# Attention output buffer divided per query half, with the output-projection steps rescheduled

A Trainium2 kernel in Tile, reviewed for correctness before it was run.

## The reference

~~~python
import numpy as np
import jax
import jax.numpy as jnp
def _softmax(x, axis=-1):
    return jax.nn.softmax(x, axis=axis)
def _gelu(x):
    return jax.nn.gelu(x, approximate=True)
def _silu(x):
    return jax.nn.silu(x)
def _sigmoid(x):
    return jax.nn.sigmoid(x)
def _layernorm(x, axis=-1, eps=1e-05):
    m = jnp.mean(x, axis=axis, keepdims=True)
    v = jnp.var(x, axis=axis, keepdims=True)
    return (x - m) / jnp.sqrt(v + eps)
def _scatter_add(tgt, idx, src, axis=0):
    return tgt.at[idx].add(src)
def _segment_sum(src, seg, n):
    return jax.ops.segment_sum(src, seg, n)
kernel_name = 'mk_recurrent_d1_jaxref_r8_1856e0'
def setup_inputs(seed: int=0):
    np.random.seed(seed)
    _w = jnp.asarray
    def _L0_attn_setup():
        import math
        import jax, jax.numpy as jnp
        import numpy as np
        N_HEADS = 32
        ALIBI_BIAS_MAX = 8
        def _alibi_slopes(n_heads, alibi_bias_max=8):
            _n = 2 ** math.ceil(math.log2(n_heads))
            m = jnp.arange(1, _n + 1, dtype=jnp.float32) * (alibi_bias_max / _n)
            slopes = 1.0 / jnp.power(2.0, m)
            if _n != n_heads:
                slopes = jnp.concatenate([slopes[1::2], slopes[::2]])[:n_heads]
            return slopes
        key = jax.random.key(seed)
        k1, k2, k3 = jax.random.split(key, 3)
        B, S, D = (1, 256, 512)
        x = jax.random.normal(k1, (B, S, D), dtype=jnp.float32)
        w_qkv = jax.random.normal(k2, (3 * D, D), dtype=jnp.float32) * 0.02
        b_qkv = jnp.zeros((3 * D,), dtype=jnp.float32)
        w_out = jax.random.normal(k3, (D, D), dtype=jnp.float32) * 0.02
        b_out = jnp.zeros((D,), dtype=jnp.float32)
        return {'x': x, 'w_qkv': w_qkv, 'b_qkv': b_qkv, 'w_out': w_out, 'b_out': b_out}
    _L0_attn_in = _L0_attn_setup()
    def _L0_ffn_setup():
        import jax, jax.numpy as jnp
        import numpy as np
        _TRIPLES = [(1, 2, 3), (1, 4, 5), (1, 7, 6), (2, 4, 6), (2, 5, 7), (3, 4, 7), (3, 6, 5)]
        def _oct_struct():
            S = np.zeros((8, 8, 8), np.float32)
            S[0, 0, 0] = 1.0
            for i in range(1, 8):
                S[0, i, i] = 1.0
                S[i, 0, i] = 1.0
                S[i, i, 0] = -1.0
            for a, b, c in _TRIPLES:
                for x, y, z in ((a, b, c), (b, c, a), (c, a, b)):
                    S[x, y, z] = 1.0
                    S[y, x, z] = -1.0
            return jnp.asarray(S)
        S_OCT = _oct_struct()
        N_EMBD = 512
        HIDDEN = 1366
        def ternary_dequant(W):
            scale = jnp.mean(jnp.abs(W))
            Wq = scale * jnp.clip(jnp.round(W / scale), -1.0, 1.0)
            return W + jax.lax.stop_gradient(Wq - W)
        def oct_ternary_linear(xp, W):
            Wq = ternary_dequant(W)
            M = jnp.einsum('jik,jod->koid', S_OCT, Wq)
            return jnp.einsum('...id,koid->...ko', xp, M)
        key = jax.random.key(seed)
        k1, k2, k3, k4 = jax.random.split(key, 4)
        B, T = (2, 256)
        d8, h8 = (N_EMBD // 8, HIDDEN // 8)
        std_in = 1.0 / np.sqrt(N_EMBD)
        std_h = 1.0 / np.sqrt(HIDDEN)
        return {'x': jax.random.normal(k1, (B, T, N_EMBD), jnp.float32), 'w_gate': jax.random.normal(k2, (8, h8, d8), jnp.float32) * std_in, 'w_up': jax.random.normal(k3, (8, h8, d8), jnp.float32) * std_in, 'w_down': jax.random.normal(k4, (8, d8, h8), jnp.float32) * std_h}
    _L0_ffn_in = _L0_ffn_setup()
    _d = {'L0_attn_x': _L0_attn_in['x'], 'L0_attn_w_qkv': _L0_attn_in['w_qkv'], 'L0_attn_b_qkv': _L0_attn_in['b_qkv'], 'L0_attn_w_out': _L0_attn_in['w_out'], 'L0_attn_b_out': _L0_attn_in['b_out'], 'L0_ffn_w_gate': _L0_ffn_in['w_gate'], 'L0_ffn_w_up': _L0_ffn_in['w_up'], 'L0_ffn_w_down': _L0_ffn_in['w_down']}
    _x0 = _d['L0_attn_x']
    _d['L0_attn_x'] = jax.random.normal(jax.random.fold_in(jax.random.key(seed), 1), (2, 1024, 512), dtype=_x0.dtype)
    del _x0
    return _d
def reference(L0_attn_x, L0_attn_w_qkv, L0_attn_b_qkv, L0_attn_w_out, L0_attn_b_out, L0_ffn_w_gate, L0_ffn_w_up, L0_ffn_w_down):
    def _L0_attn_ref(x, w_qkv, b_qkv, w_out, b_out):
        import math
        import jax, jax.numpy as jnp
        import numpy as np
        N_HEADS = 32
        ALIBI_BIAS_MAX = 8
        def _alibi_slopes(n_heads, alibi_bias_max=8):
            _n = 2 ** math.ceil(math.log2(n_heads))
            m = jnp.arange(1, _n + 1, dtype=jnp.float32) * (alibi_bias_max / _n)
            slopes = 1.0 / jnp.power(2.0, m)
            if _n != n_heads:
                slopes = jnp.concatenate([slopes[1::2], slopes[::2]])[:n_heads]
            return slopes
        B, S, D = x.shape
        H = N_HEADS
        hd = D // H
        qkv = jnp.einsum('bsd,od->bso', x, w_qkv) + b_qkv
        q, k, v = jnp.split(qkv, 3, axis=-1)
        q = q.reshape(B, S, H, hd)
        k = k.reshape(B, S, H, hd)
        v = v.reshape(B, S, H, hd)
        scale = 1.0 / math.sqrt(hd)
        scores = jnp.einsum('bqhd,bkhd->bhqk', q, k) * scale
        slopes = _alibi_slopes(H, ALIBI_BIAS_MAX)
        positions = jnp.arange(1 - S, 1, dtype=jnp.float32)
        alibi = slopes[:, None] * positions[None, :]
        scores = scores + alibi[None, :, None, :]
        causal = jnp.arange(S)[:, None] >= jnp.arange(S)[None, :]
        scores = jnp.where(causal[None, None, :, :], scores, jnp.float32(-1000000000.0))
        attn = jax.nn.softmax(scores, axis=-1)
        out = jnp.einsum('bhqk,bkhd->bqhd', attn, v).reshape(B, S, D)
        return jnp.einsum('bsd,od->bso', out, w_out) + b_out
    def _L0_ffn_ref(x, w_gate, w_up, w_down):
        import jax, jax.numpy as jnp
        import numpy as np
        _TRIPLES = [(1, 2, 3), (1, 4, 5), (1, 7, 6), (2, 4, 6), (2, 5, 7), (3, 4, 7), (3, 6, 5)]
        def _oct_struct():
            S = np.zeros((8, 8, 8), np.float32)
            S[0, 0, 0] = 1.0
            for i in range(1, 8):
                S[0, i, i] = 1.0
                S[i, 0, i] = 1.0
                S[i, i, 0] = -1.0
            for a, b, c in _TRIPLES:
                for x, y, z in ((a, b, c), (b, c, a), (c, a, b)):
                    S[x, y, z] = 1.0
                    S[y, x, z] = -1.0
            return jnp.asarray(S)
        S_OCT = _oct_struct()
        N_EMBD = 512
        HIDDEN = 1366
        def ternary_dequant(W):
            scale = jnp.mean(jnp.abs(W))
            Wq = scale * jnp.clip(jnp.round(W / scale), -1.0, 1.0)
            return W + jax.lax.stop_gradient(Wq - W)
        def oct_ternary_linear(xp, W):
            Wq = ternary_dequant(W)
            M = jnp.einsum('jik,jod->koid', S_OCT, Wq)
            return jnp.einsum('...id,koid->...ko', xp, M)
        B, T, D = x.shape
        xp = x.reshape(B, T, 8, D // 8)
        gate = oct_ternary_linear(xp, w_gate).reshape(B, T, -1)
        up = oct_ternary_linear(xp, w_up).reshape(B, T, -1)
        h = jax.nn.silu(gate) * up
        hp = h.reshape(B, T, 8, h.shape[-1] // 8)
        out = oct_ternary_linear(hp, w_down).reshape(B, T, D)
        return out
    x = L0_attn_x
    xn = _layernorm(x, axis=-1)
    s = _L0_attn_ref(xn, L0_attn_w_qkv, L0_attn_b_qkv, L0_attn_w_out, L0_attn_b_out)
    g = _silu(_L0_ffn_ref(xn, L0_ffn_w_gate, L0_ffn_w_up, L0_ffn_w_down))
    x = x + s * g
    return x
_drawn_inputs = setup_inputs
def setup_inputs(seed=0):
    import zlib
    import numpy as np
    out = dict(_drawn_inputs(seed))
    spreads = {'L0_attn_b_qkv': (0.0, 0.8), 'L0_attn_b_out': (0.0, 0.8)}
    factors = {'L0_attn_w_qkv': 8.0,
     'L0_attn_w_out': 8.0,
     'L0_ffn_w_gate': 5.778,
     'L0_ffn_w_up': 5.581,
     'L0_ffn_w_down': 5.571}
    for name, (base, spread) in spreads.items():
        noise = np.random.default_rng([zlib.crc32(name.encode()), seed]).standard_normal(out[name].shape)
        drawn = base * np.exp(spread * noise) if base else spread * noise
        out[name] = jnp.asarray(drawn.astype(out[name].dtype))
    for name, factor in factors.items():
        out[name] = (out[name] * factor).astype(out[name].dtype)
    return out
~~~

## The kernel before

This version deadlocked:

~~~text
DeadlockException: Deadlock detected!
Tile o_1_6738 (needed by I-6746, InstTensorTensor from kernel.py::516) is waiting for a slot of tag 'o' of pool 'op' (bufs=1); all of that tag's slots are held by o_0_2829.
Tile wq_1_3_8239 (needed by I-8240, InstTensorCopy from kernel.py::286) is waiting for a slot of tag 'wq' of pool 'wqp' (bufs=1); all of that tag's slots are held by wq_1_2_7228.
Tile pot_0_4_7107 (needed by I-7108, InstMatmult from kernel.py::548) is waiting for a slot of tag 'm' of pool 'ps_m' (bufs=2); all of that tag's slots are held by pt_1_0_0_6739, pt_1_0_1_7082.
Tile xr_4_7348 (needed by I-7349, InstDMACopy from kernel.py::562) is waiting for a slot of tag 'xr' of pool 'wk' (bufs=1); all of that tag's slots are held by xr_3_7114.
Tile gi_4_7350 (needed by I-7351, InstDMACopy from kernel.py::564) is waiting for a slot of tag 'ga' of pool 'wk' (bufs=1); all of that tag's slots are held by gi_3_7116.
Tile rm_1_2_1_7813 (needed by I-7814, InstTensorCopy from kernel.py::438) is waiting for a slot of tag 'rm' of pool 'wk' (bufs=2); all of that tag's slots are held by rm_1_1_1_7255, rm_1_2_0_7520.
If the tiles on a line above must be live at the same time, raise bufs= for their tag or give some of them another tag.
  line 688, in kernel: with tile.TileContext(nc) as tc:
~~~

~~~python
from contextlib import ExitStack
import numpy as np
import concourse.bass as bass
import concourse.tile as tile
from concourse import mybir
from concourse.masks import make_identity
from concourse._compat import with_exitstack
F32 = mybir.dt.float32
F32R = mybir.dt.float32r
BF16 = mybir.dt.bfloat16
AF = mybir.ActivationFunctionType
ALU = mybir.AluOpType
AX = mybir.AxisListType
PSUM = bass.MemoryType.PSUM
DRAM = bass.MemoryType.DRAM
P = 128
B, S, D = 2, 1024, 512
NT = B * S
H, HD = 32, 16
NG = H // 4
KD = D // P
C8, H8 = D // 8, 170
HID = 8 * H8
NM = (HID + P - 1) // P
EPS = 1e-5
BIG = 1e30
ROW_M, ROW_A = 16, 17
NR = 68
_TRIPLES = [(1, 2, 3), (1, 4, 5), (1, 7, 6), (2, 4, 6), (2, 5, 7), (3, 4, 7), (3, 6, 5)]
def octonion_terms():
    s = {(0, 0, 0): 1.0}
    for i in range(1, 8):
        s[0, i, i] = 1.0
        s[i, 0, i] = 1.0
        s[i, i, 0] = -1.0
    for a, b, c in _TRIPLES:
        for x, y, z in ((a, b, c), (b, c, a), (c, a, b)):
            s[x, y, z] = 1.0
            s[y, x, z] = -1.0
    terms = {}
    for (j, i, k), sign in s.items():
        assert (i, k) not in terms
        terms[i, k] = (j, sign)
    assert len(terms) == 64
    return terms
TERMS = octonion_terms()
@with_exitstack
def kernel_body(
    ctx: ExitStack,
    tc: tile.TileContext,
    x: bass.AP,
    wqk: bass.AP,
    wv: bass.AP,
    wo: bass.AP,
    bqk: bass.AP,
    bv: bass.AP,
    bo: bass.AP,
    wg: bass.AP,
    wu: bass.AP,
    wd: bass.AP,
    cmask: bass.AP,
    calibi: bass.AP,
    conehot: bass.AP,
    csel: bass.AP,
    out: bass.AP,
):
    nc = tc.nc
    const = ctx.enter_context(tc.tile_pool(name="const", bufs=1))
    ident = const.tile([P, P], F32, name="ident")
    make_identity(nc, ident)
    ones = const.tile([64, P], F32, name="ones")
    nc.gpsimd.memset(ones, 1.0)
    eps = const.tile([P, 1], F32, name="eps")
    nc.gpsimd.memset(eps, EPS)
    xnT = const.tile([P, KD, NT], F32, name="xnT")
    dram = ctx.enter_context(tc.tile_pool(name="dram", bufs=1, space=DRAM))
    gate = dram.tile([NT // P, P, D], F32, name="gate")
    with ExitStack() as ff:
        wpool = ff.enter_context(tc.tile_pool(name="ffw", bufs=1))
        mg = wpool.tile([P, KD, HID], F32R, name="mg")
        mu = wpool.tile([P, KD, HID], F32R, name="mu")
        md = wpool.tile([P, NM, D], F32R, name="md")
        scale = {n: wpool.tile([P, 3], F32, name=f"sc_{n}") for n in "gud"}
        copies = [0]
        def signed_copy(dst, src, sign):
            n = copies[0] % 4
            copies[0] += 1
            if n == 1:
                nc.scalar.mul(dst, src, sign)
            elif n == 3:
                nc.gpsimd.tensor_scalar_mul(dst, src, sign)
            else:
                nc.vector.tensor_scalar_mul(dst, src, sign)
        with tc.tile_pool(name="prep", bufs=2) as prep, tc.tile_pool(
            name="xin", bufs=6
        ) as xin, tc.tile_pool(name="nat", bufs=1) as natp, tc.tile_pool(
            name="ps_tr", bufs=3, space=PSUM
        ) as ps_tr, tc.tile_pool(name="ps_sum", bufs=2, space=PSUM) as ps_sum:
            def load_weight(src, name):
                w = prep.tile([P, HID], F32, tag="w", name=f"w_{name}", bufs=3)
                nc.scalar.dma_start(out=w[0:64, :], in_=src)
                nc.scalar.dma_start(out=w[64:128, :], in_=src)
                return w
            def ternary(w, name):
                part = prep.tile([64, 1], F32, tag="part", name=f"part_{name}")
                nc.vector.tensor_reduce(
                    part, w[0:64, :], AX.X, ALU.add, apply_absolute_value=True
                )
                tot = ps_sum.tile([P, 1], F32, tag="tot", name=f"tot_{name}")
                nc.tensor.matmul(tot, lhsT=ones, rhs=part, start=True, stop=True)
                sc = scale[name]
                n = 1.0 / (64 * HID)
                nc.vector.tensor_scalar_mul(sc[:, 0:1], tot, n)
                nc.vector.tensor_scalar_mul(sc[:, 1:2], sc[:, 0:1], 0.5)
                nc.vector.tensor_scalar_mul(sc[:, 2:3], sc[:, 0:1], -0.5)
                q = prep.tile([P, HID], F32, tag="q", name=f"q_{name}")
                nc.vector.tensor_scalar(q, w, sc[:, 2:3], None, ALU.is_lt)
                nc.vector.scalar_tensor_tensor(w, w, sc[:, 1:2], q, ALU.is_gt, ALU.subtract)
            def expand_in(w, m):
                for kt in range(KD):
                    for k in range(8):
                        for r in range(2):
                            j, sign = TERMS[2 * kt + r, k]
                            signed_copy(
                                m[r * 64 : (r + 1) * 64, kt, k * H8 : (k + 1) * H8],
                                w[r * 64 : (r + 1) * 64, j * H8 : (j + 1) * H8],
                                sign,
                            )
            def expand_down(w):
                nat = natp.tile([P, 4, HID], F32, name="nat")
                for kp in range(4):
                    for r in range(2):
                        for i in range(8):
                            j, sign = TERMS[i, 2 * kp + r]
                            signed_copy(
                                nat[r * 64 : (r + 1) * 64, kp, i * H8 : (i + 1) * H8],
                                w[r * 64 : (r + 1) * 64, j * H8 : (j + 1) * H8],
                                sign,
                            )
                for mt in range(NM):
                    fs = min(P, HID - mt * P)
                    pt = ps_tr.tile([P, 512], F32, tag="tr", name=f"ptd_{mt}")
                    for kp in range(4):
                        nc.tensor.transpose(
                            pt[:fs, kp * P : (kp + 1) * P],
                            nat[:, kp, mt * P : mt * P + fs],
                            ident,
                        )
                    nc.scalar.copy(md[:fs, mt, :], pt[:fs, :])
            def layer_norm(t):
                xt = xin.tile([P, D], F32, tag="xt", name=f"xt_{t}")
                nc.sync.dma_start(out=xt, in_=x[t * P : (t + 1) * P, :])
                st = prep.tile([P, 6], F32, tag="st", name=f"st_{t}")
                nc.vector.bn_stats(st, xt)
                mv = prep.tile([P, 2], F32, tag="mv", name=f"mv_{t}")
                nc.vector.bn_aggr(mv, st)
                sd = prep.tile([P, 1], F32, tag="sd", name=f"sd_{t}")
                nc.scalar.activation(sd, mv[:, 1:2], AF.Sqrt, bias=eps)
                rs = prep.tile([P, 1], F32, tag="rs", name=f"rs_{t}")
                nc.vector.reciprocal(rs, sd)
                xn = xin.tile([P, D], F32, tag="xn", name=f"xn_{t}", bufs=3)
                nc.vector.tensor_scalar(xn, xt, mv[:, 0:1], rs, ALU.subtract, ALU.mult)
                pt = ps_tr.tile([P, KD, P], F32, tag="tr", name=f"ptx_{t}")
                for c in range(KD):
                    nc.tensor.transpose(pt[:, c, :], xn[:, c * P : (c + 1) * P], ident)
                nc.scalar.copy(xnT[:, :, t * P : (t + 1) * P], pt)
            al_dram = dram.tile([2, H, S], F32, name="al_dram")
            al = natp.tile([H, S], F32, tag="al", name="al")
            nc.scalar.dma_start(out=al, in_=calibi)
            al2 = natp.tile([H, 2, S], F32R, tag="al2", name="al2")
            nc.vector.tensor_copy(al2[:, 0, :], al)
            nc.vector.tensor_tensor(al2[:, 1, :], al, al2[:, 0, :].bitcast(F32), ALU.subtract)
            for n in range(2):
                nc.sync.dma_start(out=al_dram[n], in_=al2[:, n, :].bitcast(F32))
            wgt = load_weight(wg, "g")
            wut = load_weight(wu, "u")
            wdt = load_weight(wd, "d")
            for t in range(4):
                layer_norm(t)
            ternary(wgt, "g")
            ternary(wut, "u")
            expand_in(wgt, mg)
            expand_in(wut, mu)
            for t in range(4, NT // P):
                layer_norm(t)
            ternary(wdt, "d")
            expand_down(wdt)
        with tc.tile_pool(name="xs", bufs=2) as xs, tc.tile_pool(
            name="hid", bufs=3
        ) as hid, tc.tile_pool(name="ps_g", bufs=2, space=PSUM) as ps_g, tc.tile_pool(
            name="ps_u", bufs=2, space=PSUM
        ) as ps_u, tc.tile_pool(name="ps_d", bufs=1, space=PSUM) as ps_d:
            NB = NT // 512
            halves, downs = {}, {}
            def split(tb):
                src = xnT[:, :, tb * 512 : (tb + 1) * 512]
                xh = xs.tile([P, KD, 512], F32R, tag="xh", name=f"xh_{tb}")
                xl = xs.tile([P, KD, 512], F32R, tag="xl", name=f"xl_{tb}")
                nc.gpsimd.tensor_copy(xh, src)
                nc.vector.tensor_tensor(xl, src, xh, ALU.subtract)
                halves[tb] = (xh, xl)
            def gate_up(tb, mt):
                fs = min(P, HID - mt * P)
                rows = slice(mt * P, mt * P + fs)
                pg = ps_g.tile([P, 512], F32, tag="pg", name=f"pg_{tb}_{mt}")
                pu = ps_u.tile([P, 512], F32, tag="pu", name=f"pu_{tb}_{mt}")
                for ps, m in ((pg, mg), (pu, mu)):
                    for kt in range(KD):
                        for n, part in enumerate(halves[tb]):
                            nc.tensor.matmul(
                                ps[:fs, :],
                                lhsT=m[:, kt, rows],
                                rhs=part[:, kt, :],
                                start=(kt == 0 and n == 0),
                                stop=(kt == KD - 1 and n == 1),
                            )
                sg = hid.tile([P, 512], F32, tag="sg", name=f"sg_{tb}_{mt}")
                nc.scalar.activation(sg[:fs, :], pg[:fs, :], AF.Silu, scale=scale["g"][:fs, 0:1])
                h = hid.tile([P, 512], F32, tag="h", name=f"h_{tb}_{mt}")
                nc.vector.scalar_tensor_tensor(
                    h[:fs, :], pu[:fs, :], scale["u"][:fs, 0:1], sg[:fs, :], ALU.mult, ALU.mult
                )
                hh = hid.tile([P, 512], F32R, tag="hh", name=f"hh_{tb}_{mt}")
                hl = hid.tile([P, 512], F32R, tag="hl", name=f"hl_{tb}_{mt}")
                nc.scalar.copy(hh[:fs, :], h[:fs, :])
                nc.gpsimd.tensor_tensor(hl[:fs, :], h[:fs, :], hh[:fs, :], ALU.subtract)
                downs[tb, mt] = (hh, hl)
            def down(tb, mt):
                fs = min(P, HID - mt * P)
                if mt == 0:
                    downs[tb] = [
                        ps_d.tile([P, 512], F32, tag=f"pd{st}", name=f"pd_{tb}_{st}")
                        for st in range(4)
                    ]
                parts = downs.pop((tb, mt))
                for st, pd in enumerate(downs[tb]):
                    for n, part in enumerate(parts):
                        nc.tensor.matmul(
                            pd,
                            lhsT=part[:fs, st * P : (st + 1) * P],
                            rhs=md[:fs, mt, :],
                            start=(mt == 0 and n == 0),
                            stop=(mt == NM - 1 and n == 1),
                        )
                if mt == NM - 1:
                    for st, pd in enumerate(downs[tb]):
                        ga = hid.tile([P, 512], F32, tag="ga", name=f"ga_{tb}_{st}", bufs=2)
                        nc.scalar.activation(ga, pd, AF.Silu, scale=scale["d"][:, 0:1])
                        nc.sync.dma_start(out=gate[tb * 4 + st], in_=ga)
            split(0)
            work = [(tb, mt) for tb in range(NB) for mt in range(NM)]
            for n, (tb, mt) in enumerate(work):
                if mt == 4 and tb + 1 < NB:
                    split(tb + 1)
                gate_up(tb, mt)
                if n:
                    down(*work[n - 1])
            down(*work[-1])
    aw = ctx.enter_context(tc.tile_pool(name="aw", bufs=1))
    wqp = ctx.enter_context(tc.tile_pool(name="wqp", bufs=1))
    stg = ctx.enter_context(tc.tile_pool(name="stg", bufs=2))
    vp = ctx.enter_context(tc.tile_pool(name="vp", bufs=2))
    pp = ctx.enter_context(tc.tile_pool(name="pp", bufs=2))
    op = ctx.enter_context(tc.tile_pool(name="op", bufs=1))
    wk = ctx.enter_context(tc.tile_pool(name="wk", bufs=2))
    spill = ctx.enter_context(tc.tile_pool(name="spill", bufs=2, space=DRAM))
    ps_e = ctx.enter_context(tc.tile_pool(name="ps_e", bufs=3, space=PSUM))
    ps_x = ctx.enter_context(tc.tile_pool(name="ps_x", bufs=2, space=PSUM))
    ps_o = ctx.enter_context(tc.tile_pool(name="ps_o", bufs=1, space=PSUM))
    ps_m = ctx.enter_context(tc.tile_pool(name="ps_m", bufs=2, space=PSUM))
    NP = NG // 2
    VC = HD + 1
    wq_raw, wq_tiles = {}, {}
    def load_wq(gp):
        t = wqp.tile([P, 2, KD, 2, 4, 32], F32, tag="wqr", name=f"wqr_{gp[0]}_{gp[1]}")
        for n in range(2):
            nc.sync.dma_start(
                out=t[:, n].rearrange("p k w h e -> p (k w h e)"), in_=wqk[2 * gp[1] + n]
            )
        wq_raw[gp] = t
    def compact_wq(gp):
        t = wq_raw.pop(gp)
        w = wqp.tile([P, KD, 2, P], F32, tag="wq", name=f"wq_{gp[0]}_{gp[1]}")
        for n in range(2):
            for k in range(KD):
                nc.gpsimd.tensor_copy(
                    w[:, k, :, n * 64 : (n + 1) * 64].rearrange("p w (h d) -> p w h d", d=HD),
                    t[:, n, k, :, :, 0:HD],
                )
        wq_tiles[gp] = w
    wv_sb = aw.tile([P, KD, D], F32, name="wv_sb")
    nc.scalar.dma_start(out=wv_sb, in_=wv.rearrange("(k p) n -> p k n", p=P))
    load_wq((0, 0))
    bqk_sb = aw.tile([P, 2, NP], F32, name="bqk_sb")
    for n in range(2):
        for i in range(4):
            nc.scalar.dma_start(
                out=bqk_sb[n * 64 + i * HD : n * 64 + (i + 1) * HD, :, :],
                in_=bqk[i * 32 : i * 32 + HD, :].rearrange(
                    "d (w g n) -> d w g n", w=2, n=2
                )[:, :, :, n],
            )
    bv_sb = aw.tile([P, D], F32, name="bv_sb")
    nc.sync.dma_start(out=bv_sb, in_=bv.partition_broadcast(P))
    mask = aw.tile([P, 512], F32, name="mask")
    nc.scalar.dma_start(out=mask, in_=cmask)
    bo_sb = aw.tile([P, D], F32, name="bo_sb")
    nc.sync.dma_start(out=bo_sb, in_=bo.partition_broadcast(P))
    wo_sb = aw.tile([P, KD, D], F32, name="wo_sb")
    nc.scalar.dma_start(out=wo_sb, in_=wo.rearrange("(k p) n -> p k n", p=P))
    q_stack, k_stack = [], []
    for n in range(2):
        q = aw.tile([P, 4, S], F32R, name=f"q_stack{n}")
        nc.gpsimd.memset(q[64:66].bitcast(F32), 1.0)
        q_stack.append(q)
        k = aw.tile([P, 4, S], F32R, name=f"k_stack{n}")
        nc.gpsimd.memset(k[64:68].bitcast(F32), -1.0)
        k_stack.append(k)
    v_tiles, o_tiles, parts = {}, {}, {}
    def v_steps(b, hh):
        def clear():
            v = vp.tile([P, 8, 16 * VC + 16], F32, tag="v", name=f"v_{b}_{hh}")
            v_tiles[b, hh] = v
            nc.gpsimd.memset(v, 1.0)
        def project(kt):
            v = v_tiles[b, hh]
            ps = ps_m.tile([P, 512], F32, tag="m", name=f"pv_{b}_{hh}_{kt}")
            for c in range(KD):
                nc.tensor.matmul(
                    ps[:, 0:256],
                    lhsT=xnT[:, c, b * S + kt * P : b * S + (kt + 1) * P],
                    rhs=wv_sb[:, c, hh * 256 : (hh + 1) * 256],
                    start=(c == 0),
                    stop=(c == KD - 1),
                )
            nc.vector.tensor_tensor(
                v[:, kt, 0 : 16 * VC].rearrange("p (h e) -> p h e", e=VC)[:, :, 0:HD],
                ps[:, 0:256].rearrange("p (h d) -> p h d", d=HD),
                bv_sb[:, hh * 256 : (hh + 1) * 256].rearrange("p (h d) -> p h d", d=HD),
                ALU.add,
            )
        return [clear] + [lambda kt=kt: project(kt) for kt in range(8)]
    def qk_steps(b, gp):
        def project(which, c):
            if which == 0 and c == 0:
                compact_wq((b, gp))
                parts[b, gp] = [
                    spill.tile([2, P, S], F32, tag=f"sp{w}", name=f"sp_{b}_{gp}_{w}")
                    for w in range(2)
                ]
                n = b * NP + gp + 1
                if n < B * NP:
                    load_wq((n // NP, n % NP))
            w = wq_tiles[b, gp]
            ps = ps_m.tile([P, 512], F32, tag="m", name=f"pqk_{b}_{gp}_{which}_{c}")
            for kt in range(KD):
                nc.tensor.matmul(
                    ps,
                    lhsT=w[:, kt, which, :],
                    rhs=xnT[:, kt, b * S + c * 512 : b * S + (c + 1) * 512],
                    start=(kt == 0),
                    stop=(kt == KD - 1),
                )
            bias = bqk_sb[:, which, gp : gp + 1]
            st = stg.tile([P, 2, 512], F32R, tag="st", name=f"st_{b}_{gp}_{which}_{c}")
            nc.scalar.activation(st[:, 0, :], ps, AF.Identity, bias=bias)
            nc.vector.scalar_tensor_tensor(
                st[:, 1, :], ps, bias, st[:, 0, :].bitcast(F32), ALU.add, ALU.subtract
            )
            nc.sync.dma_start(
                out=parts[b, gp][which][:, :, c * 512 : (c + 1) * 512].rearrange(
                    "l p n -> p l n"
                ),
                in_=st.bitcast(F32),
            )
        return [lambda w=w, c=c: project(w, c) for w in range(2) for c in range(2)]
    def fill_steps(b, g):
        n = (b * NG + g) % 2
        def step():
            q, k = parts[b, g // 2]
            lo = (g % 2) * 64
            def heads(t, l):
                return t[l, lo : lo + 64, :].rearrange("(h d) n -> d h n", d=HD)
            for r in range(4):
                rows = slice(r * HD, (r + 1) * HD)
                nc.sync.dma_start(out=q_stack[n][rows].bitcast(F32), in_=heads(q, r // 2))
                nc.sync.dma_start(out=k_stack[n][rows].bitcast(F32), in_=heads(k, r % 2))
            nc.sync.dma_start(
                out=k_stack[n][64:66].bitcast(F32), in_=al_dram[:, 4 * g : 4 * g + 4, :]
            )
        return [step]
    def max_steps(b, g, qc):
        q, k = q_stack[(b * NG + g) % 2], k_stack[(b * NG + g) % 2]
        tiles = {}
        def begin():
            tiles["mx"] = wk.tile([P, 4, 4], F32, tag="mx", name=f"mx_{b}_{g}_{qc}")
            tiles["part"] = wk.tile([P, 16], F32, tag="part", name=f"mp_{b}_{g}_{qc}")
        def step(tl, i, c):
            if (tl, i, c) == (0, 0, 0):
                begin()
            t = 4 * qc + tl
            n = 512 if c < qc else (tl + 1) * P
            ps = ps_x.tile([P, 512], F32, tag="x", name=f"s1_{b}_{g}_{t}_{c}_{i}")
            nc.tensor.matmul(
                ps[:, :n],
                lhsT=q[0:66, i, t * P : (t + 1) * P],
                rhs=k[0:66, i, c * 512 : c * 512 + n],
                start=True,
                stop=True,
            )
            pm = tiles["part"][:, tl * 4 + i : tl * 4 + i + 1]
            if c < qc:
                nc.vector.tensor_reduce(pm, ps, AX.X, ALU.max)
                return
            scr = wk.tile([P, 512], F32, tag="scr", name=f"scr_{b}_{g}_{t}_{i}", bufs=1)
            nc.vector.tensor_tensor_reduce(
                out=scr[:, :n],
                in0=ps[:, :n],
                in1=mask[:, 512 - n : 512],
                scale=1.0,
                scalar=pm if qc else -3.0e38,
                op0=ALU.add,
                op1=ALU.max,
                accum_out=tiles["mx"][:, tl, i : i + 1],
            )
        return [
            lambda tl=tl, i=i, c=c: step(tl, i, c)
            for tl in range(4)
            for c in range(qc + 1)
            for i in range(4)
        ], tiles
    def place_steps(b, g, qc, tiles):
        q = q_stack[(b * NG + g) % 2]
        def split():
            mx = tiles["mx"]
            rm = wk.tile([P, 4, 4, 2], F32, tag="rm", name=f"rm_{b}_{g}_{qc}")
            tiles["rm"] = rm
            nc.vector.tensor_copy(rm[:, :, :, 0].bitcast(F32R), mx)
            nc.vector.tensor_tensor(rm[:, :, :, 1], mx, rm[:, :, :, 0], ALU.subtract)
        def turn():
            ps = ps_m.tile([P, 512], F32, tag="m", name=f"pm_{b}_{g}_{qc}")
            for tl in range(4):
                nc.tensor.transpose(
                    ps[0:8, tl * P : (tl + 1) * P],
                    tiles["rm"][:, tl].rearrange("p h l -> p (h l)"),
                    ident,
                )
            mr = wk.tile([8, 512], F32R, tag="mr", name=f"mr_{b}_{g}_{qc}")
            nc.scalar.copy(mr, ps[0:8, :])
            for i in range(4):
                nc.sync.dma_start(
                    out=q[66:68, i, qc * 512 : (qc + 1) * 512].bitcast(F32),
                    in_=mr[2 * i : 2 * i + 2, :].bitcast(F32),
                )
        return split, turn
    def attend_steps(b, g, qc, late):
        n = (b * NG + g) % 2
        q, k = q_stack[n], k_stack[n]
        last = 4 * qc + 3
        tiles = {}
        def scores(kt, i):
            if i == 0:
                tiles[kt] = pp.tile([P, 4, 512], F32, tag="p", name=f"p_{b}_{g}_{qc}_{kt}")
            n0 = max(0, kt * P - qc * 512)
            w = 512 - n0
            ps = ps_e.tile([P, 512], F32, tag="e", name=f"s2_{b}_{g}_{qc}_{kt}_{i}")
            nc.tensor.matmul(
                ps[:, :w],
                lhsT=k[0:NR, i, kt * P : (kt + 1) * P],
                rhs=q[0:NR, i, qc * 512 + n0 : (qc + 1) * 512],
                start=True,
                stop=True,
            )
            nc.scalar.activation(tiles[kt][:, i, :w], ps[:, :w], AF.Exp, scale=0.25)
        def causal(kt):
            nc.gpsimd.affine_select(
                out=tiles[kt][:, :, 0:P],
                in_=tiles[kt][:, :, 0:P],
                pattern=[[0, 4], [1, P]],
                compare_op=ALU.is_ge,
                fill=0.0,
                base=0,
                channel_multiplier=-1,
            )
        def values(kt):
            if kt == 0:
                tiles["po"] = ps_o.tile([P, 512], F32, tag="po", name=f"po_{b}_{g}_{qc}")
            n0 = max(0, kt * P - qc * 512)
            v = v_tiles[b, g // 4]
            pr = tiles.pop(kt)
            for i in range(4):
                h = (g % 4) * 4 + i
                nc.tensor.matmul(
                    tiles["po"][32 * i : 32 * i + 32, n0:512],
                    lhsT=v[:, kt, h * VC : h * VC + 32],
                    rhs=pr[:, i, : 512 - n0],
                    start=(kt == 0),
                    stop=(kt == last),
                )
        def copy_out():
            posb = wk.tile([P, 512], F32, tag="posb", name=f"posb_{b}_{g}_{qc}", bufs=1)
            nc.scalar.copy(posb, tiles["po"])
            tiles["posb"] = posb
        def normalise():
            if (g, qc) == (0, 0):
                o_tiles[b] = op.tile([P, S // P, D], F32, tag="o", name=f"o_{b}")
            pt = ps_m.tile([P, 4, 4, 32], F32, tag="m", name=f"pt_{b}_{g}_{qc}")
            for tl in range(4):
                nc.tensor.transpose(
                    pt[:, tl, :, :].rearrange("p h e -> p (h e)"),
                    tiles["posb"][:, tl * P : (tl + 1) * P],
                    ident,
                )
            rl = wk.tile([P, 4, 4, 1], F32, tag="rl", name=f"rl_{b}_{g}_{qc}")
            nc.vector.reciprocal(rl, pt[:, :, :, HD : HD + 1])
            nc.vector.tensor_tensor(
                o_tiles[b][:, 4 * qc : 4 * qc + 4, g * 64 : (g + 1) * 64].rearrange(
                    "p t (h d) -> p t h d", d=HD
                ),
                pt[:, :, :, 0:HD],
                rl.to_broadcast([P, 4, 4, HD]),
                ALU.mult,
            )
        def drain():
            steps, late[:] = list(late), []
            for s in steps:
                s()
        steps = []
        for kt in range(last + 1):
            for i in range(4):
                steps.append(lambda kt=kt, i=i: scores(kt, i))
            if kt >= 4 * qc:
                steps.append(lambda kt=kt: causal(kt))
            if kt == 0:
                steps.append(drain)
            else:
                steps.append(lambda kt=kt: values(kt - 1))
        def leave():
            late.append(lambda: values(last))
            late.append(copy_out)
            late.append(normalise)
        return steps + [leave]
    def out_steps(b):
        turned = {}
        def turn(t):
            pt = ps_m.tile([P, 512], F32, tag="m", name=f"pot_{b}_{t}")
            for c in range(KD):
                nc.tensor.transpose(
                    pt[:, c * P : (c + 1) * P], o_tiles[b][:, t, c * P : (c + 1) * P], ident
                )
            oT = wk.tile([P, KD, P], F32, tag="oT", name=f"oT_{b}_{t}")
            nc.scalar.copy(oT.rearrange("p c q -> p (c q)"), pt)
            turned[t] = oT
        def step(t):
            if t == 0:
                turn(0)
            if t + 1 < S // P:
                turn(t + 1)
            oT = turned.pop(t)
            n = b * (S // P) + t
            xt = wk.tile([P, D], F32, tag="xr", name=f"xr_{n}", bufs=1)
            nc.sync.dma_start(out=xt, in_=x[n * P : (n + 1) * P, :])
            ga = wk.tile([P, D], F32, tag="ga", name=f"gi_{n}", bufs=1)
            nc.sync.dma_start(out=ga, in_=gate[n])
            ps = ps_m.tile([P, 512], F32, tag="m", name=f"pout_{n}")
            for c in range(KD):
                nc.tensor.matmul(
                    ps,
                    lhsT=oT[:, c, :],
                    rhs=wo_sb[:, c, :],
                    start=(c == 0),
                    stop=(c == KD - 1),
                )
            y = wk.tile([P, D], F32, tag="y", name=f"y_{n}", bufs=1)
            nc.vector.tensor_tensor(y, ps, bo_sb, ALU.add)
            nc.gpsimd.tensor_tensor(y, y, ga, ALU.mult)
            nc.gpsimd.tensor_tensor(y, y, xt, ALU.add)
            nc.sync.dma_start(out=out[n * P : (n + 1) * P, :], in_=y)
        return [lambda t=t: step(t) for t in range(S // P)]
    def merge(*lists):
        keyed = []
        for n, (steps, end) in enumerate(lists):
            for k, s in enumerate(steps):
                keyed.append(((k + 0.5) / len(steps) * end, n, k, s))
        for _, _, _, s in sorted(keyed, key=lambda e: e[:3]):
            s()
    units = [(b, g, qc) for b in range(B) for g in range(NG) for qc in range(2)]
    NU = len(units)
    fillers = {u: [] for u in range(-1, NU)}
    def spread(steps, first, last):
        first, last = max(first, -1), max(last, -1)
        for k, s in enumerate(steps):
            fillers[first + k * (last - first + 1) // len(steps)].append(s)
    for b in range(B):
        for hh in range(2):
            u = b * 2 * NG + hh * NG
            spread(v_steps(b, hh), u - 8, u - 1)
        for gp in range(NP):
            u = b * 2 * NG + 4 * gp
            spread(qk_steps(b, gp), u - 6, u - 3)
        for g in range(NG):
            u = 2 * (b * NG + g)
            spread(fill_steps(b, g), u - 2, u - 2)
        if b + 1 < B:
            u = (b + 1) * 2 * NG
            spread(out_steps(b), u + 1, u + 4)
    for s in fillers[-1]:
        s()
    late = []
    m, tiles = max_steps(*units[0])
    for s in m:
        s()
    for s in place_steps(*units[0], tiles):
        s()
    for u in range(NU):
        m, place = [], ()
        if u + 1 < NU:
            m, tiles = max_steps(*units[u + 1])
            split, turn = place_steps(*units[u + 1], tiles)
            place = (split, lambda: None, lambda: None, turn)
        merge(
            (attend_steps(*units[u], late), 1.0),
            (m + list(place), 0.8),
            (fillers[u], 1.0),
        )
    for s in late:
        s()
    for s in out_steps(B - 1):
        s()
def _constants():
    m = np.arange(1, H + 1, dtype=np.float32) * np.float32(8 / H)
    slopes = (np.float32(1.0) / np.power(np.float32(2.0), m)).astype(np.float32)
    pos = np.arange(1 - S, 1, dtype=np.float32)
    alibi = np.float32(4.0) * (slopes[:, None] * pos[None, :])
    onehot = np.zeros((H, NG, P), np.float32)
    for h in range(H):
        onehot[h, h // 4, 32 * (h % 4) + ROW_A] = 1.0
    mask = np.where(
        np.arange(512)[None, :] - 384 > np.arange(P)[:, None], np.float32(-BIG), np.float32(0.0)
    ).astype(np.float32)
    sel = np.zeros((P, 2, 4, HD), np.float32)
    for i in range(4):
        sel[32 * i + HD, 0, i, :] = 1.0
        for d in range(HD):
            sel[32 * i + d, 1, i, d] = 1.0
    return {
        "cmask": mask,
        "calibi": alibi.astype(np.float32),
        "conehot": onehot.reshape(H, NG * P),
        "csel": sel.reshape(P, 128),
    }
def _layout(i):
    a = {k: np.asarray(v) for k, v in i.items()}
    w, bias = a["L0_attn_w_qkv"], a["L0_attn_b_qkv"]
    wqk = np.zeros((NG, P, KD, 2, 4, 32), w.dtype)
    wqk[..., :HD] = w[: 2 * D].reshape(2, NG, 4, HD, KD, P).transpose(1, 5, 4, 0, 2, 3)
    bqk = np.zeros((4, 32, 2, NG), bias.dtype)
    bqk[:, :HD] = bias[: 2 * D].reshape(2, NG, 4, HD).transpose(2, 3, 0, 1)
    bqk[:, ROW_A, 0, :] = 1.0
    bqk[:, ROW_M, 1, :] = -1.0
    return {
        "x": a["L0_attn_x"].reshape(NT, D),
        "wqk": wqk.reshape(NG, P, KD * 2 * P),
        "wv": w[2 * D :].T,
        "wo": a["L0_attn_w_out"].T,
        "bqk": bqk.reshape(P, 2 * NG),
        "bv": bias[2 * D :],
        "bo": a["L0_attn_b_out"],
        "wg": a["L0_ffn_w_gate"].transpose(2, 0, 1).reshape(C8, HID),
        "wu": a["L0_ffn_w_up"].transpose(2, 0, 1).reshape(C8, HID),
        "wd": a["L0_ffn_w_down"].transpose(1, 0, 2).reshape(C8, HID),
        **_constants(),
    }
def kernel(**inputs):
    import concourse.bacc as bacc
    from concourse.bass_utils import run_bass_kernel_spmd as run
    nc = bacc.Bacc("TRN2", target_bir_lowering=False, num_devices=1)
    arrays, args = {}, []
    for name, v in _layout(inputs).items():
        v = np.ascontiguousarray(v)
        arrays[f"in_{name}_dram"] = v
        args.append(
            nc.dram_tensor(
                f"in_{name}_dram", v.shape, mybir.dt.from_np(v.dtype), kind="ExternalInput"
            ).ap()
        )
    args.append(nc.dram_tensor("out_0_dram", (NT, D), F32, kind="ExternalOutput").ap())
    with tile.TileContext(nc) as tc:
        kernel_body(tc, *args)
    r = run(nc, [arrays], core_ids=[0])
    return r.results[0]["out_0_dram"].reshape(B, S, D)
~~~

## The change

The normalised attention output of a batch used to be one `[P, 8, D]` tile in a single slot, and batch 1 could not start its tile while batch 0 was still being projected. The tile is now kept per query half, `o_tiles[b, qc]` of shape `[P, 4, D]`, in two slots that take the same SBUF as before. The output-projection steps of a batch start in that batch's last unit and run over the next two, so that each half is read out before the next batch claims its slot. Steps that would fall after the last unit go into `tail`, which runs once the final `late` work is done.

~~~diff
--- before.py
+++ after.py
@@ -260,9 +260,9 @@
     wqp = ctx.enter_context(tc.tile_pool(name="wqp", bufs=1))
     stg = ctx.enter_context(tc.tile_pool(name="stg", bufs=2))
     vp = ctx.enter_context(tc.tile_pool(name="vp", bufs=2))
     pp = ctx.enter_context(tc.tile_pool(name="pp", bufs=2))
-    op = ctx.enter_context(tc.tile_pool(name="op", bufs=1))
+    op = ctx.enter_context(tc.tile_pool(name="op", bufs=2))
     wk = ctx.enter_context(tc.tile_pool(name="wk", bufs=2))
     spill = ctx.enter_context(tc.tile_pool(name="spill", bufs=2, space=DRAM))
     ps_e = ctx.enter_context(tc.tile_pool(name="ps_e", bufs=3, space=PSUM))
     ps_x = ctx.enter_context(tc.tile_pool(name="ps_x", bufs=2, space=PSUM))
@@ -501,10 +501,10 @@
             posb = wk.tile([P, 512], F32, tag="posb", name=f"posb_{b}_{g}_{qc}", bufs=1)
             nc.scalar.copy(posb, tiles["po"])
             tiles["posb"] = posb
         def normalise():
-            if (g, qc) == (0, 0):
-                o_tiles[b] = op.tile([P, S // P, D], F32, tag="o", name=f"o_{b}")
+            if g == 0:
+                o_tiles[b, qc] = op.tile([P, 4, D], F32, tag="o", name=f"o_{b}_{qc}")
             pt = ps_m.tile([P, 4, 4, 32], F32, tag="m", name=f"pt_{b}_{g}_{qc}")
             for tl in range(4):
                 nc.tensor.transpose(
                     pt[:, tl, :, :].rearrange("p h e -> p (h e)"),
@@ -513,9 +513,9 @@
                 )
             rl = wk.tile([P, 4, 4, 1], F32, tag="rl", name=f"rl_{b}_{g}_{qc}")
             nc.vector.reciprocal(rl, pt[:, :, :, HD : HD + 1])
             nc.vector.tensor_tensor(
-                o_tiles[b][:, 4 * qc : 4 * qc + 4, g * 64 : (g + 1) * 64].rearrange(
+                o_tiles[b, qc][:, :, g * 64 : (g + 1) * 64].rearrange(
                     "p t (h d) -> p t h d", d=HD
                 ),
                 pt[:, :, :, 0:HD],
                 rl.to_broadcast([P, 4, 4, HD]),
@@ -545,9 +545,11 @@
         def turn(t):
             pt = ps_m.tile([P, 512], F32, tag="m", name=f"pot_{b}_{t}")
             for c in range(KD):
                 nc.tensor.transpose(
-                    pt[:, c * P : (c + 1) * P], o_tiles[b][:, t, c * P : (c + 1) * P], ident
+                    pt[:, c * P : (c + 1) * P],
+                    o_tiles[b, t // 4][:, t % 4, c * P : (c + 1) * P],
+                    ident,
                 )
             oT = wk.tile([P, KD, P], F32, tag="oT", name=f"oT_{b}_{t}")
             nc.scalar.copy(oT.rearrange("p c q -> p (c q)"), pt)
             turned[t] = oT
@@ -600,11 +602,14 @@
             spread(qk_steps(b, gp), u - 6, u - 3)
         for g in range(NG):
             u = 2 * (b * NG + g)
             spread(fill_steps(b, g), u - 2, u - 2)
-        if b + 1 < B:
-            u = (b + 1) * 2 * NG
-            spread(out_steps(b), u + 1, u + 4)
+    tail = []
+    for b in range(B):
+        u = (b + 1) * 2 * NG
+        for k, s in enumerate(out_steps(b)):
+            at = u - 1 + (k + 1) // 3
+            (fillers[at] if at < NU else tail).append(s)
     for s in fillers[-1]:
         s()
     late = []
     m, tiles = max_steps(*units[0])
@@ -624,9 +629,9 @@
             (fillers[u], 1.0),
         )
     for s in late:
         s()
-    for s in out_steps(B - 1):
+    for s in tail:
         s()
 def _constants():
     m = np.arange(1, H + 1, dtype=np.float32) * np.float32(8 / H)
     slopes = (np.float32(1.0) / np.power(np.float32(2.0), m)).astype(np.float32)
~~~

## The check

The check is the build for the chip, then a run in the instruction-level simulator with its race detector on. The run must end, and the outputs must be finite and agree with the reference within bounds. The ways it can end:

A. it passes
B. a data race: two accesses to the same memory (SBUF, PSUM or DRAM) that nothing orders, a PSUM bank conflict among them
C. a semaphore race: a wait that different increments can meet, or an increment or clear that is not ordered with a wait and can change what the wait sees
D. deadlock or hang: instructions wait on each other for ever, whether the build finds the cycle, the simulator stops, or the run times out
E. NaN or inf turns up in an output or on the way
F. wrong values: finite, but they differ from the reference by more than the check allows
G. a read of memory that was never written or still holds another tile's data, or an access out of bounds
H. the build refuses the kernel: no space, an operand or instruction that the hardware rules do not allow, or a check of the builder such as low-precision accumulation
I. the chip stops the program with an error

## The review, before the run

**Output tiles, the riskiest place.** Units are numbered u = 16b + 2g + qc, so NU = 32. The normalise of unit u is not run in unit u. It is queued in `late` and run by `drain` in unit u+1. First writes of tag `o` are therefore in units 1, 2, 17 and 18 for `o_0_0`, `o_0_1`, `o_1_0` and `o_1_1`.

With `at = u - 1 + (k + 1) // 3` and u = 16, batch 0's steps 0–1 land in unit 15, steps 2–4 in 16 and steps 5–7 in 17. `step(t)` turns t+1 ahead, and step 0 also turns 0. The last read of `o_0_0` is `turn(3)` in step 2 (unit 16), before unit 17's drain writes `o_1_0`. The last read of `o_0_1` is `turn(7)` in step 6 (unit 17), before unit 18. Two slots suffice in code order.

**Reading too early.** Steps 0 and 1 read `o_0_0` in unit 15, but its g = 7 columns are written by that unit's drain.
- Unit 15 has 45 attend steps with drain at index 4, so its merge key is 4.5/45 = 0.10.
- `fillers[15]` is [v project 7, qk step, out 0, out 1], so out 0 sits at 0.625.
- Step 3 first reads `o_0_1` in unit 16. That unit has 25 attend steps and drain at 5.5/25 = 0.22. Its filler list has seven entries and step 3 is at 5.5/7 = 0.786.
- For batch 1, `fillers[31]` holds only out 0 and out 1, at 0.25 and 0.75 against a drain at 0.10. Steps 2–7 are in `tail`, after `for s in late`, so `o_1_1` is complete.

Every read follows all eight column writes.

**V slots, the place that deserves least trust.** The longer `fillers[16]` moves v_1_1's `clear` to 0.071 and its `project(0)` to 0.214, both ahead of the drain at 0.22. That drain holds the last read of `v_0_1` (`values(7)` of unit 15). The memset must wait for that slot, and `pv_1_1_0` keeps one of the two `m` banks meanwhile.

`values(7)` needs only its own p tile, `po` and `v_0_1`; it needs no `m` bank and nothing from v_1_1. No max step falls between 0.214 and 0.22 (the nearest are 0.211 and 0.233), so not even in-order engines would close a cycle. The old version also had `clear` ahead of the drain (0.125), and its report names no `v` tile.

**Other waits in the old report.** wq, m, xr, ga and rm all stood behind the blocked write of `o_1`. In code order each `m` tile is written and consumed within one step. `oT` has two live at most with bufs=2. xr, ga and y turn over once per step. After unit -1, wq_(gp) ends one unit before the next compaction.

**Space.** The `o` tag takes 2 × 8 KiB, as 1 × 16 KiB before. The attention phase totals about 212.7 kB per partition against about 208 KiB: tight but unchanged. PSUM is 3+2+1+2 = 8 banks.

**Indices.** `[:, :, g*64:(g+1)*64]` has shape [P, 4, 64], as before. `o_tiles[b, t // 4][:, t % 4, …]` selects the same rows. The `g == 0` allocation runs once per (b, qc).

**Unchanged parts checked.**
- Stacks: the fill for group G runs in unit 2G−2, after all scores of group G−2 and before the maxima in 2G−1.
- `po`: four heads write separate 32-partition quadrants, so each `start` clears only its own, by the Trainium skill's PSUM page.
- Hi/lo rows give (qh+ql)(kh+kl), plus ALiBi rows, minus the split maximum.
- V padding is ones, so no unwritten column is read.
- The octonion layout, ternary thresholds and hidden size 1360 match the reference.

**Numerics.** Above the diagonal in a 128-block, ALiBi alone can add 0.84 × 127 ≈ 107 to the exponent, so `Exp` can overflow to inf there. `affine_select` replaces those entries with 0.0 before `values` reads them, so they reach no sum. This matters only if intermediates must be finite or the select multiplies.

Chances: A 0.79, B 0.02, C 0.01, D 0.06, E 0.03, F 0.04, G 0.02, H 0.02, I 0.01.

Forecast: A.

## The result

The version produced NaN or inf.

~~~text
NonfiniteError: dt.float32@s2_0_0_0_0_0_2583_set:[[512, 128], [1, 512]]_acted has 267 nonfinite elements, 0.40740966796875%
~~~

## The repair

A later version passed the same check. Against the failing version:

~~~diff
--- before.py
+++ after.py
@@ -68,8 +68,6 @@
     const = ctx.enter_context(tc.tile_pool(name="const", bufs=1))
     ident = const.tile([P, P], F32, name="ident")
     make_identity(nc, ident)
-    ones = const.tile([64, P], F32, name="ones")
-    nc.gpsimd.memset(ones, 1.0)
     eps = const.tile([P, 1], F32, name="eps")
     nc.gpsimd.memset(eps, EPS)
     xnT = const.tile([P, KD, NT], F32, name="xnT")
@@ -80,6 +78,8 @@
         mg = wpool.tile([P, KD, HID], F32R, name="mg")
         mu = wpool.tile([P, KD, HID], F32R, name="mu")
         md = wpool.tile([P, NM, D], F32R, name="md")
+        ones = wpool.tile([64, P], F32, name="ones")
+        nc.gpsimd.memset(ones, 1.0)
         scale = {n: wpool.tile([P, 3], F32, name=f"sc_{n}") for n in "gud"}
         copies = [0]
         def signed_copy(dst, src, sign):
@@ -308,6 +308,19 @@
     nc.sync.dma_start(out=bo_sb, in_=bo.partition_broadcast(P))
     wo_sb = aw.tile([P, KD, D], F32, name="wo_sb")
     nc.scalar.dma_start(out=wo_sb, in_=wo.rearrange("(k p) n -> p k n", p=P))
+    ident16 = aw.tile([P, P], BF16, name="ident16")
+    make_identity(nc, ident16)
+    mask16 = aw.tile([P, P], BF16, name="mask16")
+    nc.gpsimd.memset(mask16, 0.0)
+    nc.gpsimd.affine_select(
+        out=mask16,
+        in_=mask16,
+        pattern=[[1, P]],
+        compare_op=ALU.is_ge,
+        fill=-BIG,
+        base=0,
+        channel_multiplier=-1,
+    )
     q_stack, k_stack = [], []
     for n in range(2):
         q = aw.tile([P, 4, S], F32R, name=f"q_stack{n}")
@@ -469,19 +482,11 @@
                 lhsT=k[0:NR, i, kt * P : (kt + 1) * P],
                 rhs=q[0:NR, i, qc * 512 + n0 : (qc + 1) * 512],
                 start=True,
-                stop=True,
-            )
+                stop=(kt < 4 * qc),
+            )
+            if kt >= 4 * qc:
+                nc.tensor.matmul(ps[:, 0:P], lhsT=ident16, rhs=mask16, start=False, stop=True)
             nc.scalar.activation(tiles[kt][:, i, :w], ps[:, :w], AF.Exp, scale=0.25)
-        def causal(kt):
-            nc.gpsimd.affine_select(
-                out=tiles[kt][:, :, 0:P],
-                in_=tiles[kt][:, :, 0:P],
-                pattern=[[0, 4], [1, P]],
-                compare_op=ALU.is_ge,
-                fill=0.0,
-                base=0,
-                channel_multiplier=-1,
-            )
         def values(kt):
             if kt == 0:
                 tiles["po"] = ps_o.tile([P, 512], F32, tag="po", name=f"po_{b}_{g}_{qc}")
@@ -529,8 +534,6 @@
         for kt in range(last + 1):
             for i in range(4):
                 steps.append(lambda kt=kt, i=i: scores(kt, i))
-            if kt >= 4 * qc:
-                steps.append(lambda kt=kt: causal(kt))
             if kt == 0:
                 steps.append(drain)
             else:
~~~

## Which parts matter

Each of these was run through the same check:

- only the part of the repair at lines 83 to 83 (from `scale = {n: wpool.tile([P, 3], F32, name=f"sc_{n}") for n in "gud"}`) of the failing version: produced NaN or inf, as before
- only the part of the repair at lines 311 to 311 (from `q_stack, k_stack = [], []`) of the failing version: was refused by the build ("ValueError: Not enough space for pool "wk" with 18.625 kb per partition, max_allocated=0 in MemoryType.SB. There was 18.28125 kb per partition left /   Pool allocated at kernel.py:265 /   line 707, in kernel: kernel_body(tc, *args)")
- only the part of the repair at lines 532 to 533 (from `if kt >= 4 * qc:`) of the failing version: produced NaN or inf, as before
- the repair without its part at lines 71 to 72 (from `ones = const.tile([64, P], F32, name="ones")`) of the failing version: was refused by the build ("ValueError: Not enough space for pool "wk" with 18.625 kb per partition, max_allocated=0 in MemoryType.SB. There was 18.28125 kb per partition left /   Pool allocated at kernel.py:267 /   line 699, in kernel: kernel_body(tc, *args)")
- the repair without its part at lines 472 to 484 (from `stop=True,`) of the failing version: produced NaN or inf, as before

## Why

The fault is in `scores` and `causal`, which the change did not touch. `scores` runs `nc.scalar.activation(tiles[kt][:, i, :w], ps[:, :w], AF.Exp, scale=0.25)` over the whole score block, including keys later than the query. `causal(kt)` sets those entries to 0.0 with `nc.gpsimd.affine_select` only after the four heads' Exp steps. The Exp therefore runs on unmasked scores.

The subtracted maximum does not bound those scores. `max_steps` adds `mask` before taking the maximum, so the maximum covers only keys at or before the query. `place_steps` writes it into rows 66:68 of q, and the matching k rows hold -1.0. For a later key, the exponent is a quarter of the content difference plus slope × (distance from the key that holds the maximum). `calibi` carries the factor 4, which `scale=0.25` cancels.

The message names `s2_0_0_0_0_0`: batch 0, group 0, half 0, key block 0, head 0. Here n0 = 0 and w = 512, so the set has 128 × 512 = 65536 elements, and 267 of them is the printed 0.40740966796875%. Head 0 has slope 2^-0.25 ≈ 0.841, and fp32 exp overflows above about 88.7. ALiBi alone passes that when key minus query is at least 106, and reaches 106.8 at 127.

The pairs with difference 106 to 127 in a 128 × 128 block number 22 + 21 + … + 1 = 253. The content term moves the exact count; 267 lies close to it. The `_acted` name fits the Exp result. The error is raised on the first head's block, whose Exp step comes before its `causal` step in code order.

The previous version stopped at build with a deadlock, so it never ran these same lines. The changes to `op`, `o_tiles` and `tail` have no part in the overflow. They did let the program get past the build to this point.

The effective repair is the extra matmul `nc.tensor.matmul(ps[:, 0:P], lhsT=ident16, rhs=mask16, start=False, stop=True)` on blocks with `kt >= 4 * qc`. It adds about -1e30 in PSUM where the key is later than the query, before the Exp reads the bank. The exponent is then hugely negative and the result is 0. The columns `0:P` are the diagonal block because n0 shifts the query range. This cures the overflow at its source, since the overflowing exponent no longer arises.

The runs of parts agree:
- The repair without lines 472 to 484 (the matmul, the new `stop` and the removal of `def causal`) still gave NaN or inf. That part is necessary.
- Dropping only the call to `causal` (lines 532 to 533) changed nothing. That step is redundant after the repair and is no cure.
- Adding `ones` in `wpool` alone, with the one in `const` kept, still gave NaN or inf. Taking `ones` out of `const` is needed for space: `ident16` and `mask16` take 256 B each per partition. Adding them alone left 18.28125 kb for a pool of 18.625 kb, and so did the full repair without removing `ones` from `const`. `ones` in `const` takes 512 B, and `wpool` closes before `aw` opens.

The matmul and the `stop` change were not run apart. The evidence also does not settle whether the failing version's final outputs would have matched the reference had the run continued. No run shows how `affine_select` treats an inf input.

## On a chip

Probably no harm on a chip if `affine_select` overwrites its false entries with `fill=0.0`, because `values` reads the tile only afterwards. If the select multiplied instead, inf × 0 would give NaN. This rests on the code; nothing shown settles how the select works or what the chip's Exp returns for an exponent near 100.

## The review in hindsight

The review named the cause and chose another letter. It worked out "ALiBi alone can add 0.84 × 127 ≈ 107 to the exponent, so `Exp` can overflow to inf there". It then closed the point with "they reach no sum" and "This matters only if intermediates must be finite or the select multiplies", and gave E 0.03.

Whether intermediates must be finite was left open although it decides the case: case E covers a nonfinite value on the way, and the Exp output is one. The review also stopped at "can". Counting pairs in head 0's first diagonal block gives 253 with a difference of 106 or more, where ALiBi alone passes 88.7 before the content term is added. The overflow was thus to be expected in the first block scored.

Its closing of the slot waits held: the run got past the build. Its "tight" space estimate is borne out as well: adding 0.5 kb left `wk` 0.34375 kb short, so the failing version had about 0.16 kb to spare.

## What to carry to other kernels

When a softmax subtracts a maximum taken over masked scores, apply the same mask before the Exp, since masked entries are not bounded by that maximum. With ALiBi, multiply the steepest slope by the block width and compare the product with 88.7; the content difference adds to it, so a smaller product does not by itself rule out overflow. Zeroing the entries after the Exp has overflowed does not satisfy a check that inspects intermediate values. After a deadlock is repaired, review the unchanged numerics too, because the earlier version never ran them.
